# A change to a kernel

A Trainium2 kernel in raw Bass. Each change is traced through the code before it is run; then its result is given, and at the end why.

## The kernel

This version passes the check below. Parts that the changes do not touch are left out, as marked.

~~~python
from contextlib import ExitStack
import concourse.bass as bass
from concourse import mybir
from concourse.alu_op_type import AluOpType as ALU
F32 = mybir.dt.float32
F32R = mybir.dt.float32r
BF16 = mybir.dt.bfloat16
U32 = mybir.dt.uint32
ACT = mybir.ActivationFunctionType
AX_X = mybir.AxisListType.X
P = 128
T = 256
C = 128
H = 16
D = C // H
HEAD_ROWS = 4 * D
HEADS_IN_TILE = 3
SHIFT = HEADS_IN_TILE * HEAD_ROWS
ROWS = SHIFT + 2
HALF = H // 2
TILES = 3
GROUP = 4
GROUPS = H // GROUP
VW = 2 * D
EPS = 1e-5
NEG = -1.0e37
DMA = 16
LEAD = 5
# ... lines 29 to 38 left out
def known(eng, count):
    if not isinstance(count, int):
        eng.lower_val(count)
    return count
def attention(nc, x, ctx_t, g_x, w, x1, scratch):
    B = x.shape[0]
    TC = ctx_t.shape[2]
    CK = ctx_t.shape[1]
    NCH = -(-TC // P)
    TAIL = TC - (NCH - 1) * P
    STEPS = NCH + 2
    BSTEPS = STEPS * GROUPS
    NFULL = TC // 512
    REST = TC - NFULL * 512
    REST_W = REST + REST % 2
    SCALE = float(D) ** -0.5
    BANKS = 3
    assert BSTEPS % BANKS == 0 and GROUP * REST_W <= 512
    UNITS = [("cross", qt, i, kc) for qt in range(2) for i in range(GROUP) for kc in range(NFULL)]
    UNITS += [("cross_rest", qt, 0, 0) for qt in range(2)]
    UNITS += [("self", qt, i, 0) for qt in range(2) for i in (0, 2)]
    NU = len(UNITS)
    assert NU % BANKS == 0
    def units_at(pos):
        return range(NU * pos // STEPS, NU * (pos + 1) // STEPS)
    def target(j):
        s, pos = divmod(j + LEAD, STEPS)
        ahead, g = divmod(1 + s, GROUPS)
        return ahead, g, pos
    def in_half(g, i):
        h8 = GROUP * (g % 2) + i
        return g // 2, h8, h8 // HEADS_IN_TILE, h8 % HEADS_IN_TILE
    qs, kself_s, kx_s, ys = scratch["q"], scratch["kself"], scratch["kx"], scratch["y"]
    Wq, Wk, Wv, Wcq, Wp = w["Wq"], w["Wk"], w["Wv"], w["Wcq"], w["Wp"]
    with ExitStack() as ctx:
        def sb(name, shape, dt=F32):
            return ctx.enter_context(nc.sbuf_tensor(name, shape, dt))
        def psum(name, shape):
            return ctx.enter_context(nc.psum_tensor(name, shape, F32))
        def sem(name):
            return ctx.enter_context(nc.semaphore(name))
        wq_sb, wk_sb, wv_sb, wcq_sb, wp_sb = (sb(f"{n}_sb", [P, C]) for n in ("wq", "wk", "wv", "wcq", "wp"))
        wck_sb, wcv_sb = sb("wck_sb", [CK, C]), sb("wcv_sb", [CK - 1, C])
        bias_sb = sb("bias_sb", [P, 3])
        v_bias, bp_row = sb("v_bias", [P, 2, C]), sb("bp_row", [P, C])
        gate_in, gate = sb("gate_in", [P, 1]), sb("gate", [P, 1])
        ident = sb("ident", [P, P])
        ident_b = sb("ident_b", [P, P], BF16)
        mask_q = sb("mask_q", [P, 2, T], BF16)
        mask_k = sb("mask_k", [P, 2, T], BF16)
        minus_half = sb("minus_half", [P, 2])
        kx = [sb(f"kx{i}", [ROWS, TILES, TC], F32R) for i in range(2)]
        kself = [sb(f"kself{i}", [ROWS, TILES, T], F32R) for i in range(2)]
        qx = [sb(f"qx{i}", [ROWS, HALF, T], F32R) for i in range(2)]
        qself = [sb(f"qself{i}", [ROWS, HALF, T], F32R) for i in range(2)]
        v_all = sb("v_all", [P, STEPS, C])
        v_half = [sb(f"v_half{i}", [P, STEPS, HALF, VW]) for i in range(2)]
        x_in, xn, x_res = sb("x_in", [P, 2, C]), sb("xn", [P, 2, C]), sb("x_res", [P, 2, C])
        xn_t = sb("xn_t", [P, T])
        stats, joined, mean = sb("stats", [P, 2, 6]), sb("joined", [P, 2, 6]), sb("mean", [P, 2])
        var_eps, rstd = sb("var_eps", [P, 2]), sb("rstd", [P, 2])
        ctx_in = sb("ctx_in", [CK, TC])
        parts = sb("parts", [P, 3, 2, T], F32R)
        ck_parts = sb("ck_parts", [P, 2, TC], F32R)
        max_x = sb("max_x", [P, GROUP, 2, NFULL + 1])
        max_s = sb("max_s", [P, GROUP, 2])
        neg_max = sb("neg_max", [P, 2, GROUP * 2])
        shift = sb("shift", [P, 2, 2 * GROUP * 2], F32R)
        shift_t = sb("shift_t", [4 * GROUP * 2, P], F32R)
        probs = sb("probs", [P, 3, GROUP * T])
        y_raw = sb("y_raw", [P, 2, 2, T])
        y_in = sb("y_in", [P, 2, 2, T])
        y_rec, y_nrm = sb("y_rec", [P, 2, T]), sb("y_nrm", [P, 2, T])
        y_sum = sb("y_sum", [P, T])
        att = sb("att", [P, 2, C])
        x_new = sb("x_new", [P, 2, C])
        ps_s = psum("ps_s", [P, BANKS, 2, T])
        ps_a = psum("ps_a", [P, BANKS, 512])
        ps_m = psum("ps_m", [P, 512])
        ps_y = psum("ps_y", [P, 2, T])
        consts_in = sem("consts_in")
        zeroed = sem("zeroed")
        ones_set = sem("ones_set")
        masks_zero = sem("masks_zero")
        masks_set = sem("masks_set")
        gate_set = sem("gate_set")
        x_loaded = sem("x_loaded")
        ctx_loaded = sem("ctx_loaded")
        stats_done = sem("stats_done")
        joined_1, joined_2 = sem("joined_1"), sem("joined_2")
        eps_done = sem("eps_done")
        rstd_done = sem("rstd_done")
        xn_done = sem("xn_done")
        xnt_ps = sem("xnt_ps")
        xnt_done = sem("xnt_done")
        qk_ps = sem("qk_ps")
        qk_hi = sem("qk_hi")
        qk_lo = sem("qk_lo")
        cq_ps = sem("cq_ps")
        cq_hi = sem("cq_hi")
        cq_lo = sem("cq_lo")
        ck_ps = sem("ck_ps")
        ck_hi = sem("ck_hi")
        ck_lo = sem("ck_lo")
        cv_ps = sem("cv_ps")
        cv_done = sem("cv_done")
        v_ps = sem("v_ps")
        v_done = sem("v_done")
        qk_stored = sem("qk_stored")
        kx_stored = sem("kx_stored")
        half_in = [sem("half0_in"), sem("half1_in")]
        vhalf_done = [sem("vhalf0_done"), sem("vhalf1_done")]
        unit_ready = sem("unit_ready")
        unit_reduced = sem("unit_reduced")
        neg_done = sem("neg_done")
        shift_hi = sem("shift_hi")
        shift_lo = sem("shift_lo")
        shift_ps = sem("shift_ps")
        shift_t_done = sem("shift_t_done")
        shift_in = sem("shift_in")
        scores_ready = sem("scores_ready")
        exp_done = sem("exp_done")
        pv_done = sem("pv_done")
        y_copied = sem("y_copied")
        y_stored = [sem("y_stored_even"), sem("y_stored_odd")]
        y_loaded = sem("y_loaded")
        rec_done = sem("rec_done")
        nrm_done = sem("nrm_done")
        ysum_done = sem("ysum_done")
        xres_loaded = sem("xres_loaded")
        out_ps = sem("out_ps")
        att_done = sem("att_done")
        x1_done = sem("x1_done")
        x1_stored = sem("x1_stored")
        HALF_DMAS = 3 + 2 + 2 * HEADS_IN_TILE
        NCK = -(-TC // 512)
        NCV = -(-NCH // 4)
        N_CONST = 12
        J_LN, J_XN, J_XT, J_QK, J_CQ, J_REC, J_OUT = 2, 3, 4, 6, 8, 8, 12
        J_CK = [14, 16, 18, 20][:NCK]
        J_CV = [22, 24, 27, 29][:NCV]
        J_V = 31
        J_SHIFT = [STEPS * g + 10 for g in range(GROUPS)]
        block = ctx.enter_context(nc.Block())
        @block.sync
        def _(sp):
            def load_x(c):
                sp.wait_ge(masks_zero, 1)
                if not (isinstance(c, int) and c == 0):
                    sp.wait_ge(xn_done, c)
                sp.dma_start(x_in[:, :, :], x[c, :, :].rearrange("(t p) c -> p t c", p=P)).then_inc(x_loaded, DMA)
                sp.wait_ge(masks_zero, 1)
                if not (isinstance(c, int) and c == 0):
                    sp.wait_ge(cv_ps, c * NCV)
                sp.dma_start(ctx_in[:, :], ctx_t[c, :, :]).then_inc(ctx_loaded, DMA)
# ... lines 194 to 205 left out
            def store_k_parts(c):
                sp.wait_ge(masks_zero, 1)
                sp.wait_ge(ck_lo, (c + 1) * NCK)
                for a in range(2):
                    for b in range(2):
                        sp.dma_start(kx_s[c, :, a, b, :, :], ck_parts[:, b, :].bitcast(F32)).then_inc(kx_stored, DMA)
            def load_half(c, half):
                q_rows, k_rows = known(sp, (c + 1) * 12 * DMA), known(sp, (c + 1) * 4 * DMA)
                read = known(sp, 2 * (c - 1) * BSTEPS + (half + 1) * BSTEPS)
                sp.wait_ge(masks_zero, 1)
                sp.wait_ge(qk_stored, q_rows)
                sp.wait_ge(kx_stored, k_rows)
                if not (isinstance(c, int) and c == 0):
                    sp.wait_ge(scores_ready, read)
                h0 = half * HALF
                kxr = kx_s[c, h0:h0 + HALF].rearrange("h a b d n -> (h a b d) n")
                ksr = kself_s[c, h0:h0 + HALF].rearrange("h a b d n -> (h a b d) n")
                for g in range(TILES):
                    r0, r1 = g * SHIFT, min((g + 1) * SHIFT, HALF * HEAD_ROWS)
                    sp.dma_start(kx[half][0:r1 - r0, g, :].bitcast(F32), kxr[r0:r1, :]).then_inc(half_in[half], DMA)
                sp.dma_start(kself[half][0:SHIFT, 0:2, :].bitcast(F32),
                             ksr[0:2 * SHIFT, :].rearrange("(g r) n -> r g n", g=2)).then_inc(half_in[half], DMA)
                sp.dma_start(kself[half][0:HALF * HEAD_ROWS - 2 * SHIFT, 2, :].bitcast(F32),
                             ksr[2 * SHIFT:, :]).then_inc(half_in[half], DMA)
                for st, dst in enumerate((qself[half], qx[half])):
                    src = qs[c, st, h0:h0 + HALF].rearrange("h a b d n -> (a b d) h n")
                    for q in range(HEADS_IN_TILE):
                        sp.dma_start(dst[q * HEAD_ROWS:(q + 1) * HEAD_ROWS, q:HALF:HEADS_IN_TILE, :].bitcast(F32),
                                     src[:, q:HALF:HEADS_IN_TILE, :]).then_inc(half_in[half], DMA)
            def store_shift(s, g):
                sp.wait_ge(shift_t_done, s + 1)
                n = GROUP * 2
                for part in range(2):
                    for st, dst in enumerate((qx[g // 2], qself[g // 2])):
                        r = (part * 2 + st) * n
                        h0 = GROUP * (g % 2)
                        sp.dma_start(dst[SHIFT + part:SHIFT + part + 1, h0:h0 + GROUP, :].bitcast(F32),
                                     shift_t[r:r + n, :].bitcast(F32)).then_inc(shift_in, DMA)
            def store_y(b, g):
                copied = known(sp, GROUPS * b + g + 1)
                sp.wait_ge(masks_zero, 1)
                sp.wait_ge(y_copied, copied)
                for i in range(GROUP):
                    sp.dma_start(ys[b, :, GROUP * g + i, :, :].rearrange("s r q -> r s q"),
                                 y_raw[32 * i:32 * i + VW, g % 2, :, :]).then_inc(y_stored[g % 2], DMA)
            def load_y(b):
                stored = known(sp, (b + 1) * (GROUPS // 2) * GROUP * DMA)
                sp.wait_ge(masks_zero, 1)
                for even_odd in y_stored:
                    sp.wait_ge(even_odd, stored)
                for st in range(2):
                    for part in range(2):
                        sp.dma_start(y_in[:, st, part, :],
                                     ys[b, st, :, part * D:(part + 1) * D, :]
                                     ).then_inc(y_loaded, DMA)
                sp.dma_start(x_res[:, :, :], x[b, :, :].rearrange("(t p) c -> p t c", p=P)).then_inc(xres_loaded, DMA)
            def store_x1(b):
                sp.wait_ge(masks_zero, 1)
                sp.wait_ge(x1_done, b + 1)
                sp.dma_start(x1[b, :, :].rearrange("(t p) c -> p t c", p=P), x_new[:, :, :]).then_inc(x1_stored, DMA)
            def element(b, first, last):
                if not last:
                    load_x(b + 1)
                if not first:
                    load_half(b, 1)
                    store_y(b - 1, GROUPS - 1)
                    load_y(b - 1)
                if not last:
                    store_q_parts(b + 1)
                store_shift(GROUPS * b + 1, 1)
                if not first:
                    store_x1(b - 1)
                store_y(b, 0)
                if not last:
                    store_k_parts(b + 1)
                store_shift(GROUPS * b + 2, 2)
                store_y(b, 1)
                if not last:
                    load_half(b + 1, 0)
                store_shift(GROUPS * b + 3, 3)
                store_y(b, 2)
                if not last:
                    store_shift(GROUPS * b + 4, 0)
            load_x(0)
            for dst, src in ((wq_sb, Wq), (wk_sb, Wk), (wcq_sb, Wcq), (wv_sb, Wv), (wp_sb, Wp),
                             (wck_sb, w["Wck"]), (wcv_sb, w["Wcv"])):
                sp.dma_start(dst[:, :], src).then_inc(consts_in, DMA)
            sp.dma_start(bias_sb[:, :], w["qk_bias"]).then_inc(consts_in, DMA)
            for st, n in enumerate(("bcv", "bv")):
                sp.dma_start(v_bias[:, st, :], w[n].rearrange("(a n) -> a n", a=1).broadcast_to([P, C])).then_inc(consts_in, DMA)
            sp.dma_start(bp_row[:, :], w["bp"].rearrange("(a n) -> a n", a=1).broadcast_to([P, C])).then_inc(consts_in, DMA)
            sp.dma_start(gate_in[:, :], g_x.rearrange("(a n) -> a n", a=1).broadcast_to([P, 1])).then_inc(consts_in, DMA)
            store_q_parts(0)
            store_k_parts(0)
            sp.wait_ge(zeroed, 1)
            sp.wait_ge(ones_set, 1)
            load_half(0, 0)
            load_half(0, 1)
            store_shift(0, 0)
            element(0, True, False)
            with sp.Fori(1, B - 1) as b:
                element(b, False, False)
            element(B - 1, False, True)
            store_y(B - 1, GROUPS - 1)
            load_y(B - 1)
            store_x1(B - 1)
            sp.wait_ge(x1_stored, B * DMA)
        @block.tensor
        def _(pe):
            def scores(b, j, pair):
                g, t = divmod(j, STEPS)
                k = 2 * (BSTEPS * b + j) + pair
                if not (isinstance(k, int) and k < BANKS):
                    pe.wait_ge(exp_done, k - BANKS + 1)
                if t == 0 and pair == 0:
                    pe.wait_ge(shift_in, (GROUPS * b + g + 1) * 4 * DMA)
                out = ps_s[:, (2 * j + pair) % BANKS, :, :]
                own = t - NCH
                if own >= 0:
                    qs_ = slice(own * P, (own + 1) * P)
                    pe.matmul(out[:, :, qs_], ident_b[:, :], mask_k[:, own:own + 1, qs_].broadcast_to([P, 2, P]),
                              start=True, stop=False, skip_group_check=True)
                for i in (2 * pair, 2 * pair + 1):
                    half, h8, tile, _ = in_half(g, i)
                    if own < 0:
                        n = P if t < NCH - 1 else TAIL
                        mm = pe.matmul(out[0:n, i % 2, :], kx[half][:, tile, t * P:t * P + n],
                                       qx[half][:, h8, :], start=True, stop=True)
                    else:
                        mm = pe.matmul(out[:, i % 2, :], kself[half][:, tile, own * P:(own + 1) * P],
                                       qself[half][:, h8, :], start=False, stop=(i % 2 == 1), skip_group_check=True)
                mm.then_inc(scores_ready, 1)
            def unit(b, g, u):
                number = NU * (GROUPS * b + g) + u
                if not (isinstance(number, int) and number < BANKS):
                    pe.wait_ge(unit_reduced, number - BANKS + 1)
                kind, qt, i0, kc = UNITS[u]
                out = ps_a[:, u % BANKS, :]
                q = slice(qt * P, (qt + 1) * P)
                if kind == "cross":
                    half, h8, tile, _ = in_half(g, i0)
                    mm = pe.matmul(out, qx[half][0:SHIFT, h8, q], kx[half][0:SHIFT, tile, kc * 512:(kc + 1) * 512],
                                   start=True, stop=True)
                elif kind == "cross_rest":
                    for i in range(GROUP):
                        half, h8, tile, _ = in_half(g, i)
                        mm = pe.matmul(out[:, i * REST_W:(i + 1) * REST_W], qx[half][0:SHIFT, h8, q],
                                       kx[half][0:SHIFT, tile, TC - REST_W:TC], start=True, stop=True)
                else:
                    out = out.rearrange("p (i n) -> p i n", n=T)
                    pe.matmul(out[:, :, q], ident_b[:, :], mask_q[:, qt:qt + 1, q].broadcast_to([P, 2, P]),
                              start=True, stop=False, skip_group_check=True)
                    for i in (i0, i0 + 1):
                        half, h8, tile, _ = in_half(g, i)
                        mm = pe.matmul(out[:, i - i0, :], qself[half][0:SHIFT, h8, q],
                                       kself[half][0:SHIFT, tile, :], start=False, stop=(i == i0 + 1),
                                       skip_group_check=True)
                mm.then_inc(unit_ready, 1)
            def operands_here(b, g):
                if g % 2 == 0:
                    pe.wait_ge(half_in[g // 2], (b + 1) * HALF_DMAS * DMA)
            def pv(b, j):
                g, t = divmod(j, STEPS)
                pe.wait_ge(exp_done, 2 * (BSTEPS * b + j) + 2)
                if t == 0:
                    if not (isinstance(b, int) and GROUPS * b + g == 0):
                        pe.wait_ge(y_copied, GROUPS * b + g)
                    if g % 2 == 0:
                        pe.wait_ge(vhalf_done[g // 2], b + 1)
# ... lines 375 to 387 left out
            def shift_job(s):
                pe.wait_ge(shift_lo, s + 1)
                pe.transpose(ps_m[0:4 * GROUP * 2, 0:P], shift[:, :, :].rearrange("p a n -> p (a n)").bitcast(F32),
                             ident[:, :]).then_inc(shift_ps, 1)
            def xn_job(c):
                pe.wait_ge(xn_done, c + 1)
                if not (isinstance(c, int) and c == 0):
                    pe.wait_ge(shift_t_done, GROUPS * c - GROUPS + 1)
                for t in range(2):
                    mm = pe.transpose(ps_m[:, t * P:(t + 1) * P], xn[:, t, :], ident[:, :])
                mm.then_inc(xnt_ps, 1)
            def qk_job(c):
                pe.wait_ge(xnt_done, c + 1)
                pe.matmul(ps_m[:, 0:T], wq_sb[:, :], xn_t[:, :], start=True, stop=True)
                pe.matmul(ps_m[:, T:2 * T], wk_sb[:, :], xn_t[:, :], start=True, stop=True).then_inc(qk_ps, 1)
            def cq_job(c):
                pe.wait_ge(qk_lo, c + 1)
                pe.matmul(ps_m[:, 0:T], wcq_sb[:, :], xn_t[:, :], start=True, stop=True).then_inc(cq_ps, 1)
            def ck_job(c, n):
                if n > 0:
                    pe.wait_ge(ck_lo, c * NCK + n)
                else:
                    pe.wait_ge(cq_lo, c + 1)
                    pe.wait_ge(ctx_loaded, (c + 1) * DMA)
                k0, k1 = n * 512, min((n + 1) * 512, TC)
                pe.matmul(ps_m[:, 0:k1 - k0], wck_sb[:, :], ctx_in[:, k0:k1], start=True, stop=True).then_inc(ck_ps, 1)
            def cv_job(c, n):
                if n > 0:
                    pe.wait_ge(cv_done, c * NCV + n)
                else:
                    pe.wait_ge(ck_lo, (c + 1) * NCK)
                for ch in range(4 * n, min(4 * n + 4, NCH)):
                    k = P if ch < NCH - 1 else TAIL
                    mm = pe.matmul(ps_m[0:k, (ch - 4 * n) * C:(ch - 4 * n + 1) * C], ctx_in[0:CK - 1, ch * P:ch * P + k],
                                   wcv_sb[:, :], start=True, stop=True)
                mm.then_inc(cv_ps, 1)
            def v_job(c):
                pe.wait_ge(cv_done, (c + 1) * NCV)
                for t in range(2):
                    mm = pe.matmul(ps_m[:, t * C:(t + 1) * C], xn_t[:, t * P:(t + 1) * P], wv_sb[:, :],
                                   start=True, stop=True)
                mm.then_inc(v_ps, 1)
            def out_job(b):
                pe.wait_ge(ysum_done, b + 1)
                for t in range(2):
                    mm = pe.matmul(ps_m[:, t * C:(t + 1) * C], y_sum[:, t * P:(t + 1) * P], wp_sb[:, :],
                                   start=True, stop=True)
                mm.then_inc(out_ps, 1)
            def element(b, first, last):
                for j in range(BSTEPS):
                    ahead, g, pos = target(j)
                    mine = [] if last and ahead else list(units_at(pos))
                    for pair in range(2):
                        if j + 1 < BSTEPS:
                            scores(b, j + 1, pair)
                        elif not last:
                            scores(b + 1, 0, pair)
                        if mine and pos == 0 and pair == 0:
                            operands_here(b + ahead, g)
                        if mine:
                            unit(b + ahead, g, mine[pair])
                    if not last:
                        if j == J_XT:
                            xn_job(b + 1)
                        if j == J_QK:
                            qk_job(b + 1)
                        if j == J_CQ:
                            cq_job(b + 1)
                        if j in J_CK:
                            if j == J_CK[0] and not first:
                                pe.wait_ge(att_done, b)
                            if j in J_CK[:1]:
                                pe.wait_ge(shift_t_done, GROUPS * b + 2)
                            ck_job(b + 1, J_CK.index(j))
                        if j in J_CV:
                            if j == J_CV[2]:
                                pe.wait_ge(shift_t_done, GROUPS * b + 3)
                            cv_job(b + 1, J_CV.index(j))
                        if j == J_V:
                            v_job(b + 1)
                    if j == J_OUT and not first:
                        pe.wait_ge(shift_t_done, GROUPS * b + 2)
                        out_job(b - 1)
                    if j in J_SHIFT and not (last and j == J_SHIFT[-1]):
                        k = J_SHIFT.index(j)
                        if k == 0 and not last:
                            pe.wait_ge(cq_lo, b + 2)
                        if k == 0 and last:
                            pe.wait_ge(shift_t_done, GROUPS * b + 1)
                        if k == 1 and not last:
                            pe.wait_ge(cv_done, (b + 1) * NCV + 2)
                        if k == 1 and last:
                            pe.wait_ge(att_done, b)
                        if k == 2 and not last:
                            pe.wait_ge(v_done, b + 2)
                        if k == 2 and last or k == 3:
                            pe.wait_ge(shift_t_done, GROUPS * b + k + 1)
                        shift_job(GROUPS * b + 1 + k)
                    pv(b, j)
            pe.wait_ge(consts_in, N_CONST * DMA)
            pe.wait_ge(masks_set, 4)
            xn_job(0)
            qk_job(0)
            cq_job(0)
            for n in range(NCK):
                ck_job(0, n)
            for n in range(NCV):
                cv_job(0, n)
            v_job(0)
            pe.wait_ge(ones_set, 1)
            operands_here(0, 0)
            for u in range(NU):
                unit(0, 0, u)
            pe.wait_ge(v_done, 1)
            shift_job(0)
            for pos in range(LEAD):
                for u in units_at(pos):
                    unit(0, 1, u)
            scores(0, 0, 0)
            scores(0, 0, 1)
            element(0, True, False)
            with pe.Fori(1, B - 1) as b:
                element(b, False, False)
            element(B - 1, False, True)
            pe.wait_ge(shift_t_done, GROUPS * B)
            out_job(B - 1)
        @block.scalar
        def _(act):
            def exp(b, j):
                g, t = divmod(j, STEPS)
                if not (isinstance(b, int) and BSTEPS * b + j < 3):
                    act.wait_ge(pv_done, BSTEPS * b + j - 2)
                n = TAIL if t == NCH - 1 else P
                q0 = P if t == NCH + 1 else 0
                dst = probs[0:n, j % 3, :].rearrange("p (i q) -> p i q", q=T)
                for pair in range(2):
                    act.wait_ge(scores_ready, 2 * (BSTEPS * b + j) + pair + 1)
                    act.activation(dst[:, 2 * pair:2 * pair + 2, q0:T], ps_s[0:n, (2 * j + pair) % BANKS, :, q0:T],
                                   ACT.Exp, scale=SCALE).then_inc(exp_done, 1)
            def copy_y(b, g):
                act.wait_ge(pv_done, BSTEPS * b + (g + 1) * STEPS)
                if not (isinstance(b, int) and GROUPS * b + g < 2):
                    act.wait_ge(y_stored[g % 2], (GROUPS // 2 * b + g // 2) * GROUP * DMA)
                act.activation(y_raw[:, g % 2, :, :], ps_y[:, :, :], ACT.Copy).then_inc(y_copied, 1)
            def xnt(c):
                act.wait_ge(xnt_ps, c + 1)
                if not (isinstance(c, int) and c == 0):
                    act.wait_ge(v_ps, c)
                act.activation(xn_t[:, :], ps_m[:, 0:T], ACT.Copy).then_inc(xnt_done, 1)
            def qk(c):
                act.wait_ge(qk_ps, c + 1)
                if not (isinstance(c, int) and c == 0):
                    act.wait_ge(qk_stored, c * 12 * DMA)
                for i in range(2):
                    a = act.activation(parts[:, i, 0, :], ps_m[:, i * T:(i + 1) * T], ACT.Identity, bias=bias_sb[:, i:i + 1])
                a.then_inc(qk_hi, 1)
            def cq(c):
                act.wait_ge(cq_ps, c + 1)
                act.activation(parts[:, 2, 0, :], ps_m[:, 0:T], ACT.Identity, bias=bias_sb[:, 2:3]).then_inc(cq_hi, 1)
            def ck(c, n):
                act.wait_ge(ck_ps, c * NCK + n + 1)
                if n == 0 and not (isinstance(c, int) and c == 0):
                    act.wait_ge(kx_stored, c * 4 * DMA)
                k0, k1 = n * 512, min((n + 1) * 512, TC)
                act.activation(ck_parts[:, 0, k0:k1], ps_m[:, 0:k1 - k0], ACT.Copy).then_inc(ck_hi, 1)
            def cv(c, n):
                act.wait_ge(cv_ps, c * NCV + n + 1)
                if n == 0 and not (isinstance(c, int) and c == 0):
                    act.wait_ge(vhalf_done[1], c)
                full = min(4 * n + 4, NCH - 1) - 4 * n
                a = None
                if full > 0:
                    a = act.activation(v_all[:, 4 * n:4 * n + full, :],
                                       ps_m[:, 0:full * C].rearrange("p (a c) -> p a c", c=C), ACT.Copy)
                if 4 * n + 4 >= NCH:
                    a = act.activation(v_all[0:TAIL, NCH - 1, :], ps_m[0:TAIL, full * C:(full + 1) * C], ACT.Copy)
                a.then_inc(cv_done, 1)
            def shift_rows(s):
                act.wait_ge(shift_ps, s + 1)
                if not (isinstance(s, int) and s == 0):
                    act.wait_ge(shift_in, s * 4 * DMA)
                act.activation(shift_t[:, :], ps_m[0:4 * GROUP * 2, 0:P], ACT.Copy).then_inc(shift_t_done, 1)
            def element(b, first, last):
                for j in range(BSTEPS):
                    if j + 1 < BSTEPS:
                        exp(b, j + 1)
                    elif not last:
                        exp(b + 1, 0)
                    if j % STEPS == STEPS - 1:
                        copy_y(b, j // STEPS)
                    if not last:
                        if j == J_XT:
                            xnt(b + 1)
                        if j == J_QK:
                            qk(b + 1)
                        if j == J_CQ:
                            cq(b + 1)
                        if j in J_CK:
                            ck(b + 1, J_CK.index(j))
                        if j in J_CV:
                            cv(b + 1, J_CV.index(j))
                    if j in J_SHIFT and not (last and j == J_SHIFT[-1]):
                        shift_rows(GROUPS * b + 1 + J_SHIFT.index(j))
# ... lines 591 to 595 left out
            for n in range(NCK):
                ck(0, n)
            act.wait_ge(zeroed, 1)
            for n in range(NCV):
                cv(0, n)
# ... lines 601 to 607 left out
        def _(dve):
# ... lines 609 to 633 left out
            def ln_stats(c):
                dve.wait_ge(x_loaded, (c + 1) * DMA)
                for t in range(2):
                    a = nc.vector.bn_stats(stats[:, t, :], x_in[:, t, :])
                a.then_inc(stats_done, 1)
                dve.wait_ge(stats_done, c + 1)
                join_stats(nc, dve, stats, joined, mean, var_eps, joined_1, joined_2, eps_done, c)
            def ln_apply(c):
                dve.wait_ge(rstd_done, c + 1)
                for t in range(2):
                    a = nc.vector.tensor_scalar(xn[:, t, :], x_in[:, t, :], mean[:, t:t + 1], rstd[:, t:t + 1],
                                                ALU.subtract, ALU.mult)
                a.then_inc(xn_done, 1)
            def lo_part(out_lo, hi, src, bias):
                return nc.vector.scalar_tensor_tensor(out_lo, src, bias, hi.bitcast(F32), ALU.add, ALU.subtract)
            def qk(c):
                dve.wait_ge(qk_hi, c + 1)
                for i in range(2):
                    a = lo_part(parts[:, i, 1, :], parts[:, i, 0, :], ps_m[:, i * T:(i + 1) * T], bias_sb[:, i:i + 1])
                a.then_inc(qk_lo, 1)
            def cq(c):
                dve.wait_ge(cq_hi, c + 1)
                lo_part(parts[:, 2, 1, :], parts[:, 2, 0, :], ps_m[:, 0:T], bias_sb[:, 2:3]).then_inc(cq_lo, 1)
            def ck(c, n):
                dve.wait_ge(ck_hi, c * NCK + n + 1)
                k0, k1 = n * 512, min((n + 1) * 512, TC)
                nc.vector.tensor_tensor(ck_parts[:, 1, k0:k1], ps_m[:, 0:k1 - k0], ck_parts[:, 0, k0:k1].bitcast(F32),
                                        ALU.subtract).then_inc(ck_lo, 1)
            def v(c):
                dve.wait_ge(v_ps, c + 1)
                if not (isinstance(c, int) and c == 0):
                    dve.wait_ge(vhalf_done[1], c)
                nc.vector.tensor_copy(v_all[:, NCH:NCH + 2, :],
                                      ps_m[:, 0:2 * C].rearrange("p (a c) -> p a c", c=C)).then_inc(v_done, 1)
            def reciprocals(b):
                dve.wait_ge(y_loaded, (b + 1) * 4 * DMA)
                if not (isinstance(b, int) and b == 0):
                    dve.wait_ge(nrm_done, b)
                nc.vector.reciprocal(y_rec[:, :, :], y_in[:, :, 1, :]).then_inc(rec_done, 1)
            def residual(b):
                dve.wait_ge(out_ps, b + 1)
                dve.wait_ge(xres_loaded, (b + 1) * DMA)
                nc.vector.tensor_tensor(att[:, :, :], ps_m[:, 0:2 * C].rearrange("p (a c) -> p a c", c=C),
                                        bp_row[:, :].rearrange("p (a c) -> p a c", a=1).broadcast_to([P, 2, C]),
                                        ALU.add).then_inc(att_done, 1)
                dve.wait_ge(att_done, b + 1)
                if not (isinstance(b, int) and b == 0):
                    dve.wait_ge(x1_stored, b * DMA)
                nc.vector.scalar_tensor_tensor(x_new[:, :, :], att[:, :, :], gate[:, 0:1], x_res[:, :, :],
                                               ALU.mult, ALU.add).then_inc(x1_done, 1)
            def element(b, first, last):
                for j in range(BSTEPS):
                    ahead, g, pos = target(j)
                    if not (last and ahead):
                        for u in units_at(pos):
                            reduce_unit(b + ahead, g, u)
                        if pos == STEPS - 1:
                            shift_parts(b + ahead, g)
                    if not last:
                        if j == J_LN:
                            ln_stats(b + 1)
                        if j == J_XN:
                            ln_apply(b + 1)
                        if j == J_QK + 1:
                            qk(b + 1)
                        if j == J_CQ + 1:
                            cq(b + 1)
                        if j - 1 in J_CK:
                            ck(b + 1, J_CK.index(j - 1))
                        if j == J_V + 1:
                            v(b + 1)
                    if not first:
                        if j == J_REC:
                            reciprocals(b - 1)
                        if j == J_OUT + 1:
                            residual(b - 1)
            ln_stats(0)
            ln_apply(0)
            nc.vector.memset(ps_y[:, :, :], 0.0)
            nc.vector.memset(v_all[64:P, NCH - 1, :], 0.0)
            for i in range(2):
                nc.vector.memset(kx[i][64:ROWS, TILES - 1, :].bitcast(F32), 0.0)
                nc.vector.memset(kself[i][64:ROWS, TILES - 1, :].bitcast(F32), 0.0)
                nc.vector.memset(qx[i][:, :, :].bitcast(F32), 0.0)
                a = nc.vector.memset(qself[i][:, :, :].bitcast(F32), 0.0)
            a.then_inc(zeroed, 1)
            dve.wait_ge(zeroed, 1)
            for i in range(2):
                nc.vector.memset(kx[i][SHIFT:ROWS, :, :].bitcast(F32), 1.0)
                a = nc.vector.memset(kself[i][SHIFT:ROWS, :, :].bitcast(F32), 1.0)
            a.then_inc(ones_set, 1)
            dve.wait_ge(consts_in, N_CONST * DMA)
            qk(0)
            cq(0)
            for n in range(NCK):
                ck(0, n)
            v(0)
            for u in range(NU):
                reduce_unit(0, 0, u)
            shift_parts(0, 0)
            for pos in range(LEAD):
                for u in units_at(pos):
                    reduce_unit(0, 1, u)
            dve.wait_ge(gate_set, 1)
            element(0, True, False)
            with dve.Fori(1, B - 1) as b:
                element(b, False, False)
            element(B - 1, False, True)
            reciprocals(B - 1)
            residual(B - 1)
        @block.gpsimd
        def _(pool):
            def fill_v_half(b, half):
                pool.wait_ge(cv_done, (b + 1) * NCV)
                pool.wait_ge(v_done, b + 1)
                if not (isinstance(b, int) and b == 0):
                    pool.wait_ge(pv_done, (b - 1) * BSTEPS + (half + 1) * (BSTEPS // 2))
                for st, (n0, n1) in enumerate(((0, NCH), (NCH, NCH + 2))):
                    src = v_all[:, n0:n1, half * HALF * D:(half + 1) * HALF * D].rearrange("p n (h d) -> p n h d", d=D)
                    bias = v_bias[:, st:st + 1, half * HALF * D:(half + 1) * HALF * D].rearrange("p n (h d) -> p n h d", d=D)
                    a = nc.gpsimd.tensor_tensor(v_half[half][:, n0:n1, :, 0:D], src,
                                                bias.broadcast_to([P, n1 - n0, HALF, D]), ALU.add)
                a.then_inc(vhalf_done[half], 1)
            def rstd_of(c):
                pool.wait_ge(eps_done, c + 1)
                nc.gpsimd.tensor_tensor(rstd[:, :], var_eps[:, :], minus_half[:, :], ALU.pow).then_inc(rstd_done, 1)
            def normalise(b):
                pool.wait_ge(rec_done, b + 1)
                nc.gpsimd.tensor_tensor(y_nrm[:, :, :], y_in[:, :, 0, :], y_rec[:, :, :], ALU.mult).then_inc(nrm_done, 1)
                pool.wait_ge(nrm_done, b + 1)
                if not (isinstance(b, int) and b == 0):
                    pool.wait_ge(out_ps, b)
                nc.gpsimd.tensor_tensor(y_sum[:, :], y_nrm[:, 0, :], y_nrm[:, 1, :], ALU.add).then_inc(ysum_done, 1)
            def element(b, first, last):
                if not first:
                    fill_v_half(b, 1)
                if not last:
                    rstd_of(b + 1)
                if not first:
                    normalise(b - 1)
                if not last:
                    fill_v_half(b + 1, 0)
            nc.gpsimd.memset(minus_half[:, :], -0.5).then_inc(masks_zero, 1)
            pool.wait_ge(masks_zero, 1)
            rstd_of(0)
            for m in (ident, ident_b):
                nc.gpsimd.memset(m[:, :], 0.0).then_inc(masks_zero, 1)
            for m in (mask_q, mask_k):
                nc.gpsimd.memset(m[:, :, :], 0.0).then_inc(masks_zero, 1)
            pool.wait_ge(masks_zero, 5)
            for m in (ident, ident_b):
                nc.gpsimd.affine_select(out=m[:, :], in_=m[:, :], compare_op=ALU.not_equal, fill=1.0, base=0,
                                        pattern=[[-1, P]], channel_multiplier=1).then_inc(masks_set, 1)
            nc.gpsimd.affine_select(out=mask_q[:, :, :], in_=mask_q[:, :, :], compare_op=ALU.is_ge, fill=NEG, base=0,
                                    pattern=[[P, 2], [-1, T]], channel_multiplier=1).then_inc(masks_set, 1)
            nc.gpsimd.affine_select(out=mask_k[:, :, :], in_=mask_k[:, :, :], compare_op=ALU.is_ge, fill=NEG, base=0,
                                    pattern=[[-P, 2], [1, T]], channel_multiplier=-1).then_inc(masks_set, 1)
            for i in range(2):
                nc.gpsimd.memset(v_half[i][:, :, :, D:VW], 1.0)
            pool.wait_ge(zeroed, 1)
            pool.wait_ge(consts_in, N_CONST * DMA)
            fill_v_half(0, 0)
            fill_v_half(0, 1)
            element(0, True, False)
            with pool.Fori(1, B - 1) as b:
                element(b, False, False)
            element(B - 1, False, True)
            normalise(B - 1)
def experts(nc, x1, g_f, w, out):
    R = x1.shape[0]
    E, _, HID = w["w1"].shape
    TR = 512
    NT = R // TR
    SUB = TR // P
    M = HID // P
    NE = E + 1
    RING_H = 3
    RING_O = 3
    assert NE * M % RING_H == 0
    with ExitStack() as ctx:
        def sb(name, shape, dt=F32):
            return ctx.enter_context(nc.sbuf_tensor(name, shape, dt))
        def psum(name, shape):
            return ctx.enter_context(nc.psum_tensor(name, shape, F32))
        def sem(name):
            return ctx.enter_context(nc.semaphore(name))
        up_w, down_w = sb("up_w", [P, NE, HID]), sb("down_w", [P, E, M, C])
        up_hi, up_lo = sb("up_hi", [P, NE, HID], F32R), sb("up_lo", [P, NE, HID], F32R)
        down_hi, down_lo = sb("down_hi", [P, E, M, C], F32R), sb("down_lo", [P, E, M, C], F32R)
        up_b = sb("up_b", [P, NE, M])
        rw2_sb = sb("rw2_sb", [P, M, E])
        rb2_row = sb("rb2_row", [P, E])
        b2_sb = sb("b2_sb", [2 * E, C])
        gate_in, gate = sb("fgate_in", [P, 1]), sb("fgate", [P, 1])
        ident = sb("fident", [P, P])
        select = sb("select", [2 * E, E, P], F32R)
        expert_no = sb("expert_no", [P, E])
        minus_half = sb("fminus_half", [P, SUB])
        x_in = sb("fx_in", [P, 2, SUB, C])
        xn = sb("fxn", [P, SUB, C])
        x_hi, x_lo = sb("x_hi", [P, 2, TR], F32R), sb("x_lo", [P, 2, TR], F32R)
        stats, joined, mean = sb("fstats", [P, SUB, 6]), sb("fjoined", [P, SUB, 6]), sb("fmean", [P, SUB])
        var_eps, rstd = sb("fvar_eps", [P, SUB]), sb("frstd", [P, SUB])
        hid = sb("hid", [P, 2, M, TR])
        hid_hi, hid_lo = sb("hid_hi", [P, 2, M, TR], F32R), sb("hid_lo", [P, 2, M, TR], F32R)
        logits = sb("logits", [P, SUB, E])
        best = sb("best", [P, SUB, 8])
        best_at = sb("best_at", [P, SUB, 8], U32)
        best_no = sb("best_no", [P, SUB, 2])
        diff = sb("diff", [P, SUB])
        half_tanh = sb("half_tanh", [P, SUB])
        prob = sb("prob", [P, 2, SUB])
        pick = sb("pick", [P, 2, SUB, E])
        gates = sb("gates", [P, SUB, E])
        gate_parts = sb("gate_parts", [P, SUB, 2, E], F32R)
        gates_t = sb("gates_t", [2 * E, TR], F32R)
        spread = sb("spread", [P, 2, TR])
        weighed = sb("weighed", [P, 2, TR])
        acc = sb("acc", [P, TR])
        y = sb("fy", [P, 2, SUB, C])
        ps_h = psum("ps_h", [P, RING_H, TR])
        ps_o = psum("ps_o", [P, RING_O, TR])
        ps_t = psum("ps_t", [P, TR])
        ps_g = psum("ps_g", [P, TR])
        w_in = sem("w_in")
        w_loaded = [sem(f"w_loaded{e}") for e in range(NE)]
        w_hi_act, w_hi_pool = sem("w_hi_by_scalar"), sem("w_hi_by_gpsimd")
        w_split = sem("w_split")
        small_set = sem("small_set")
# ... lines 863 to 881 left out
        N_W = 6
        block = ctx.enter_context(nc.Block())
        def first_tile(r):
            return isinstance(r, int) and r == 0
        def hidden_slot(slot, e):
            return (slot * NE + e) % 2
        @block.sync
        def _(sp):
            def load(r, slot):
                sp.dma_start(x_in[:, slot, :, :], x1[bass.ds(r * TR, TR), :].rearrange("(t p) c -> p t c", p=P)
                             ).then_inc(x_loaded[slot], DMA)
            def store(r, slot):
                sp.wait_ge(w_in, N_W * DMA)
                sp.wait_ge(y_done, r + 1)
                sp.dma_start(out[bass.ds(r * TR, TR), :].rearrange("(t p) c -> p t c", p=P), y[:, slot, :, :]
                             ).then_inc(y_stored[slot], DMA)
# ... lines 898 to 922 left out
            def transpose_x(r):
                pe.wait_ge(xn_done, r + 1)
                if not first_tile(r):
                    pe.wait_ge(gates_t_done, r)
                for t in range(SUB):
                    mm = pe.transpose(ps_t[:, t * P:(t + 1) * P], xn[:, t, :], ident[:, :])
                mm.then_inc(xnt_ps, 1)
# ... lines 930 to 940 left out
            def router_down(r, slot):
                pe.wait_ge(silu_done, (NE * r + 1) * M)
                for t in range(SUB):
                    for m in range(M):
                        mm = pe.matmul(ps_t[:, t * E:(t + 1) * E],
                                       hid[:, hidden_slot(slot, 0), m, t * P:(t + 1) * P],
                                       rw2_sb[:, m, :], start=(m == 0), stop=(m == M - 1))
                mm.then_inc(logits_ps, 1)
# ... lines 949 to 961 left out
            def transpose_gates(r):
                pe.wait_ge(gates_lo, r + 1)
                for t in range(SUB):
                    mm = pe.transpose(ps_t[0:2 * E, t * P:(t + 1) * P],
                                      gate_parts[:, t, :, :].rearrange("p a e -> p (a e)").bitcast(F32), ident[:, :])
                mm.then_inc(gates_ps, 1)
            def spread_gates(r, e):
                if e == 1:
                    pe.wait_ge(gates_t_done, r + 1)
                    if not first_tile(r):
                        pe.wait_ge(y_done, r)
                else:
                    pe.wait_ge(spread_done, E * r + e - 1)
                pe.matmul(ps_g[:, :], select[:, e - 1, :], gates_t[:, :], start=True, stop=True).then_inc(spread_ps, 1)
            def turn_output(r):
                pe.wait_ge(added, (E - 1) * (r + 1))
                for t in range(SUB):
                    rows = slice(t * P, (t + 1) * P)
                    pe.matmul(ps_g[:, rows], acc[:, rows], ident[:, :], start=True, stop=False)
                    mm = pe.matmul(ps_g[:, rows], gates_t[:, rows].bitcast(F32), b2_sb[:, :], start=False, stop=True)
                mm.then_inc(out_ps, 1)
# ... lines 983 to 1025 left out
            def weights_hi(e):
                act.wait_ge(w_loaded[e], (1 if e == 0 else 2) * DMA)
                a = act.activation(up_hi[:, e, :], up_w[:, e, :], ACT.Copy)
                if e > 0:
                    a = act.activation(down_hi[:, e - 1, :, :], down_w[:, e - 1, :, :], ACT.Copy)
                a.then_inc(w_hi_act, 1)
            def x_parts_hi(r, slot):
                act.wait_ge(xnt_ps, r + 1)
                if not (isinstance(r, int) and r < 2):
                    act.wait_ge(up_ready, NE * M * (r - 1))
                act.activation(x_hi[:, slot, :], ps_t[:, :], ACT.Copy).then_inc(x_hi_done, 1)
# ... lines 1037 to 1045 left out
            def hidden_hi(r, slot, e, m):
                act.wait_ge(silu_done, (NE * r + e) * M + m + 1)
                hs = hidden_slot(slot, e)
                act.activation(hid_hi[:, hs, m, :], hid[:, hs, m, :], ACT.Copy).then_inc(hid_hi_done, 1)
            def copy_gates_t(r):
                act.wait_ge(gates_ps, r + 1)
                if not first_tile(r):
                    act.wait_ge(out_ps, r)
                act.activation(gates_t[:, :], ps_t[0:2 * E, :], ACT.Copy).then_inc(gates_t_done, 1)
            def copy_spread(r, e):
                n = E * r + e
                act.wait_ge(spread_ps, n)
                if not (isinstance(n, int) and n < 3):
                    act.wait_ge(weighed_done, n - 2)
                act.activation(spread[:, e % 2, :], ps_g[:, :], ACT.Copy).then_inc(spread_done, 1)
# ... lines 1061 to 1100 left out
        def _(dve):
# ... lines 1102 to 1111 left out
            def row_stats(pair, slot):
                r = 2 * pair + slot
                dve.wait_ge(x_loaded[slot], (pair + 1) * DMA)
                for t in range(SUB):
                    a = nc.vector.bn_stats(stats[:, t, :], x_in[:, slot, t, :])
                a.then_inc(stats_done, 1)
            def join(r):
                dve.wait_ge(stats_done, r + 1)
                join_stats(nc, dve, stats, joined, mean, var_eps, joined_1, joined_2, eps_done, r)
# ... lines 1121 to 1128 left out
            def x_parts_lo(r, slot):
                dve.wait_ge(x_hi_done, r + 1)
                nc.vector.tensor_tensor(x_lo[:, slot, :], ps_t[:, :], x_hi[:, slot, :].bitcast(F32), ALU.subtract
                                        ).then_inc(x_lo_done, 1)
            def hidden_lo(r, slot, e, m):
                dve.wait_ge(hid_hi_done, (E * r + e - 1) * M + m + 1)
                hs = hidden_slot(slot, e)
                nc.vector.tensor_tensor(hid_lo[:, hs, m, :], hid[:, hs, m, :], hid_hi[:, hs, m, :].bitcast(F32),
                                        ALU.subtract).then_inc(hid_lo_done, 1)
# ... lines 1138 to 1188 left out
            def finish(pair, slot):
                dve.wait_ge(out_ps, 2 * pair + slot + 1)
                if not (isinstance(pair, int) and pair == 0):
                    dve.wait_ge(y_stored[slot], pair * DMA)
                nc.vector.scalar_tensor_tensor(y[:, slot, :, :], ps_g[:, :].rearrange("p (t c) -> p t c", c=C),
                                               gate[:, 0:1], x_in[:, slot, :, :], ALU.mult, ALU.add).then_inc(y_done, 1)
# ... lines 1195 to 1256 left out
            finish(NT // 2 - 1, 1)
        @block.gpsimd
        def _(pool):
            nc.gpsimd.memset(minus_half[:, :], -0.5)
            nc.gpsimd.memset(ident[:, :], 0.0).then_inc(ident_set, 1)
            pool.wait_ge(ident_set, 1)
            nc.gpsimd.affine_select(out=ident[:, :], in_=ident[:, :], compare_op=ALU.not_equal, fill=1.0, base=0,
                                    pattern=[[-1, P]], channel_multiplier=1).then_inc(ident_set, 1)
            def rstd_of(r):
                pool.wait_ge(eps_done, r + 1)
                nc.gpsimd.tensor_tensor(rstd[:, :], var_eps[:, :], minus_half[:, :], ALU.pow).then_inc(rstd_done, 1)
            rstd_of(0)
            for e in range(2, NE):
                pool.wait_ge(w_loaded[e], 2 * DMA)
                nc.gpsimd.tensor_copy(up_hi[:, e, :], up_w[:, e, :])
                nc.gpsimd.tensor_copy(down_hi[:, e - 1, :, :], down_w[:, e - 1, :, :]).then_inc(w_hi_pool, 1)
            with pool.Fori(1, NT) as r:
                rstd_of(r)
def build(nc, a, out):
    B, _, _ = a["x"].shape
    TC = a["ctx_t"].shape[2]
    scratch = {
        "q": nc.dram_tensor("q_rows", [B, 2, H, 2, 2, D, T], F32, kind="Internal").ap(),
        "kself": nc.dram_tensor("kself_rows", [B, H, 2, 2, D, T], F32, kind="Internal").ap(),
        "kx": nc.dram_tensor("kx_rows", [B, H, 2, 2, D, TC], F32, kind="Internal").ap(),
        "y": nc.dram_tensor("y_rows", [B, 2, H, VW, T], F32, kind="Internal").ap(),
    }
    x1 = nc.dram_tensor("x1", [B, T, C], F32, kind="Internal").ap()
# ... lines 1285 to 1288 left out
def kernel(**inputs):
# ... lines 1290 to 1302 left out
    for n, v in i.items():
        v = np.ascontiguousarray(v)
        arrays[f"in_{n}"] = v
        aps[n] = nc.dram_tensor(f"in_{n}", v.shape, _mybir.dt.from_np(v.dtype), kind="ExternalInput").ap()
    out = nc.dram_tensor("out", i["x"].shape, _mybir.dt.from_np(i["x"].dtype), kind="ExternalOutput").ap()
# ... lines 1308 to 1311 left out
~~~

## The check

Each version is built for the chip and then run in the instruction-level simulator with its race detector on. The run must end, and the outputs must be finite and agree with the reference within bounds. A version can fail by a data race, a semaphore race, a deadlock, NaN or inf, wrong values, a read of memory that it has not written, or a refusal by the build. The simulator fills memory that was never written with NaN and refuses most reads of bytes that still belong to an earlier tile.

## Change 1, to the kernel above

~~~diff
--- before.py
+++ after.py
@@ -119,6 +119,7 @@
         consts_in = sem("consts_in")
         zeroed = sem("zeroed")
         ones_set = sem("ones_set")
+        half1_zeroed, half1_set = sem("half1_zeroed"), sem("half1_set")
         masks_zero = sem("masks_zero")
         masks_set = sem("masks_set")
         gate_set = sem("gate_set")
@@ -300,6 +301,7 @@
             sp.wait_ge(zeroed, 1)
             sp.wait_ge(ones_set, 1)
             load_half(0, 0)
+            sp.wait_ge(half1_set, 2)
             load_half(0, 1)
             store_shift(0, 0)
             element(0, True, False)
@@ -495,6 +497,7 @@
                 cv_job(0, n)
             v_job(0)
             pe.wait_ge(ones_set, 1)
+            pe.wait_ge(half1_set, 2)
             operands_here(0, 0)
             for u in range(NU):
                 unit(0, 0, u)
@@ -711,21 +714,20 @@
             ln_apply(0)
             nc.vector.memset(ps_y[:, :, :], 0.0)
             nc.vector.memset(v_all[64:P, NCH - 1, :], 0.0)
-            for i in range(2):
-                nc.vector.memset(kx[i][64:ROWS, TILES - 1, :].bitcast(F32), 0.0)
-                nc.vector.memset(kself[i][64:ROWS, TILES - 1, :].bitcast(F32), 0.0)
-                nc.vector.memset(qx[i][:, :, :].bitcast(F32), 0.0)
-                a = nc.vector.memset(qself[i][:, :, :].bitcast(F32), 0.0)
-            a.then_inc(zeroed, 1)
+            nc.vector.memset(qx[0][:, :, :].bitcast(F32), 0.0)
+            nc.vector.memset(qself[0][:, :, :].bitcast(F32), 0.0)
+            nc.vector.memset(kself[0][64:ROWS, TILES - 1, :].bitcast(F32), 0.0)
+            nc.vector.memset(kx[0][64:ROWS, TILES - 1, :].bitcast(F32), 0.0).then_inc(zeroed, 1)
             dve.wait_ge(zeroed, 1)
-            for i in range(2):
-                nc.vector.memset(kx[i][SHIFT:ROWS, :, :].bitcast(F32), 1.0)
-                a = nc.vector.memset(kself[i][SHIFT:ROWS, :, :].bitcast(F32), 1.0)
-            a.then_inc(ones_set, 1)
             dve.wait_ge(consts_in, N_CONST * DMA)
             qk(0)
+            nc.vector.memset(kself[0][SHIFT:ROWS, :, :].bitcast(F32), 1.0)
             cq(0)
             for n in range(NCK):
+                if n < TILES:
+                    a = nc.vector.memset(kx[0][SHIFT:ROWS, n, :].bitcast(F32), 1.0)
+                if n == TILES - 1:
+                    a.then_inc(ones_set, 1)
                 ck(0, n)
             v(0)
             for u in range(NU):
@@ -788,6 +790,15 @@
                                     pattern=[[P, 2], [-1, T]], channel_multiplier=1).then_inc(masks_set, 1)
             nc.gpsimd.affine_select(out=mask_k[:, :, :], in_=mask_k[:, :, :], compare_op=ALU.is_ge, fill=NEG, base=0,
                                     pattern=[[-P, 2], [1, T]], channel_multiplier=-1).then_inc(masks_set, 1)
+            nc.gpsimd.memset(qx[1][:, :, :].bitcast(F32), 0.0)
+            nc.gpsimd.memset(qself[1][:, :, :].bitcast(F32), 0.0).then_inc(half1_zeroed, 1)
+            pool.wait_ge(half1_zeroed, 1)
+            nc.gpsimd.memset(kself[1][64:ROWS, TILES - 1, :].bitcast(F32), 0.0)
+            nc.gpsimd.memset(kx[1][64:ROWS, TILES - 1, :].bitcast(F32), 0.0).then_inc(half1_zeroed, 1)
+            pool.wait_ge(half1_zeroed, 2)
+            nc.gpsimd.memset(kself[1][SHIFT:ROWS, :, :].bitcast(F32), 1.0).then_inc(half1_set, 1)
+            nc.gpsimd.memset(kx[1][SHIFT:ROWS, :, :].bitcast(F32), 1.0).then_inc(half1_set, 1)
+            pool.wait_ge(half1_set, 2)
             for i in range(2):
                 nc.gpsimd.memset(v_half[i][:, :, :, D:VW], 1.0)
             pool.wait_ge(zeroed, 1)
~~~

### Trace

1. The hunks in order:
 - Semaphores: `half1_zeroed` and `half1_set` are added.
 - SP queue: `sp.wait_ge(half1_set, 2)` goes between `load_half(0, 0)` and `load_half(0, 1)`.
 - PE queue: `pe.wait_ge(half1_set, 2)` goes after `pe.wait_ge(ones_set, 1)`.
 - DVE: only half 0 of `qx`, `qself`, `kself`, `kx` is zeroed. The ones in rows 96:98 are spread between `qk(0)`, `cq(0)` and the `ck(0, n)` trips.
 - Pool: the zero and one memsets of half 1 move here, after the `affine_select` calls.

2. Sizes. `D = 8`, `HEAD_ROWS = 32`, `SHIFT = 96`, `ROWS = 98`, `TILES = 3`. TC is not printed, but the asserts pin it. `BSTEPS % 3 == 0` with `GROUPS = 4` needs NCH + 2 divisible by 3. `NU = 8*NFULL + 2 + 4` divisible by 3 needs NFULL divisible by 3. `J_CV[2]` is used, so NCV >= 3 and NCH >= 9; NCV and NCK have at most four job positions for the later elements. Hence NFULL = 3. `GROUP * REST_W <= 512` gives REST <= 128, so TC lies in 1536 to 1664. NCH is 12 or 13, and the STEPS rule leaves 13. So TC is 1537 to 1664, NCK = 4, NCV = 4, STEPS = 15.

3. Is `ones_set` incremented at all, and once? The loop `for n in range(NCK)` runs n = 0, 1, 2, 3. At n = 0, 1, 2 a `kx[0][SHIFT:ROWS, n, :]` memset is issued, and at n = 2 `a.then_inc(ones_set, 1)` fires, with `a` the tile 2 memset. Trip 3 does neither. The count reaches 1 and all three tiles are covered. With NCK below 3 it would never fire, which step 2 excludes.

4. Can moving `ones_set` later make a cycle? Before the increment DVE passes `qk(0)` (wait `qk_hi` 1), `cq(0)` (`cq_hi` 1), `ck(0,0)` and `ck(0,1)` (`ck_hi` 1 and 2).
 - PE issues `xn_job(0)` through `v_job(0)` before its `ones_set` wait; those jobs need `xn_done`, `xnt_done`, `qk_lo`, `cq_lo`, `ck_lo`, `ctx_loaded`, `cv_done`.
 - `ck_job(0, 1)` needs `ck_lo >= 1`, from DVE's `ck(0,0)`, which precedes the increment. `ck_job(0, 3)` needs `ck_lo >= 3`, from DVE's third trip, which only waits on `ck_hi`.
 - ACT's `ck(0, n)` trips wait on `ck_ps`. Its `act.wait_ge(zeroed, 1)` is met early by DVE. The scalar start lines just before are left out; the printed waits do not involve `ones_set`.
 - SP waits on `ones_set` only after `store_k_parts(0)`, which needs `ck_lo >= 4`, later in DVE's queue than the increment. DVE needs nothing from SP beyond `consts_in` and `x_loaded`, issued before the stores.
 No edge leads back.

5. Does `zeroed` still cover what its waiters rely on? DVE order is `ps_y`, `v_all`, `qx[0]`, `qself[0]`, `kself[0]`, `kx[0]` with the increment on the last. The Trainium skill calls the VectorE queue strict FIFO, and says a held-or-drained next op does not start until the pipe empties; completions therefore run in queue order. ACT's `cv` into `v_all` and SP's loads of half 0 are behind `zeroed`. Pool's `fill_v_half(0, 0)` keeps its own `zeroed` wait and does not touch half 1 of the q and k operands.

6. Zero then one in the same bytes, half 0: `kself[0][64:98, 2]` and `kx[0][64:98, 2]` are zeroed, then rows 96:98 set to 1.0. `dve.wait_ge(zeroed, 1)` lies between, so both overwrites are ordered. The `kself[0]` memset carries no increment, but it precedes the `kx[0]` memset that raises `ones_set` on the same FIFO, with several waited instructions between.

7. Could the half 0 ones meet the DMAs of `load_half(0, 0)`? These write rows 0:96 of tiles 0 and 1 and rows 0:64 of tile 2, so the rows are disjoint, and SP passes `ones_set` first anyway.

8. Half 1 on Pool, values by hand. `qx[1]` memset, then `qself[1]` with `half1_zeroed` to 1; wait 1. `kself[1]` zeros, then `kx[1]` zeros to 2; wait 2. `kself[1]` ones put `half1_set` at 1, `kx[1]` ones at 2; wait 2. Each wait asks for the full count so far, and all increments come from one engine, so no other increment can meet it.

9. Two of these memsets, `qx[1]` and the `kself[1]` zeros, carry no increment of their own. Is their end implied? The skill warns that consecutive Pool instructions are no barrier between Q7 cores: core k starts N+1 once its own share of N is done. Yet an instruction completes only when all eight cores signal, and each core has by then finished its share of N. So completion of `qself[1]` implies completion of `qx[1]`, and likewise `kx[1]` zeros imply `kself[1]` zeros. The overlap of zeros and ones in rows 96:98 of tile 2 additionally has the explicit wait for 2. The cross-core hazard concerns reading another core's partitions, and a memset reads nothing.

10. Who touches half 1 first? SP's `load_half(0, 1)` comes after `sp.wait_ge(half1_set, 2)` and writes `kx[1]`, `kself[1]`, `qself[1]`, `qx[1]`. Its internal waits do not replace that one, but it stands directly before. `load_half(0, 0)` writes only index 0. `store_shift(0, 0)` goes to `qx[0]`; `qx[1]` is first reached with g = 2, far later on the same queue. PE reads half 1 first in units for g = 2, after both its own `half1_set` wait and `operands_here` on `half_in[1]`. No access escapes.

11. Does Pool reach its memsets without a circular wait? It passes `masks_zero`, `rstd_of(0)` (needs `eps_done` from DVE's `ln_stats(0)`) and the masks, all before. `masks_set` reaches 4 before the new code, so PE's start does not depend on it. The SP and PE waits on `half1_set` therefore end. `fill_v_half` comes later than before, but its consumers wait on `vhalf_done`.

12. Are the new operands legal? Pool memsets go to SBUF only, fp32 through `bitcast(F32)`, starting at partitions 0, 64 and 96 with 98, 34 and 2 rows, the same starts DVE used. No PSUM operand is involved. Two semaphores add to well under a hundred, against the 256 on the core, of which some are reserved. No SBUF is added.

13. Does any read find unwritten bytes? `scores` reads 98 rows: rows 0:96 of tiles 0 and 1 by DMA, tile 2 rows 64:96 zeroed, rows 96:98 ones. `qx` and `qself` are zeroed whole, then head rows and shift rows are loaded. Both halves match the former state. `reduce_unit` and `shift_parts` are left out, but the change leaves their inputs as they were.

14. Weighing: no fault followed from any step. The riskiest access is the write of `qx[1]` by `load_half(0, 1)` over the un-incremented Pool memset; it closes with `sp.wait_ge(half1_set, 2)`, behind Pool's own `half1_zeroed` waits. The next is the `ones_set` increment inside the loop, closed by NCK = 4. The forecast is that the version passes.

Verdict before the run: it passes the check (chance of passing: 91 in 100).

### Result

The version passed the check.

## Why change 1 passed

A near version failed with a data race:

~~~text
RaceCondition: Serialization hazard (Pool instruction with Q7 core 4 writing SBUF partitions 64-79 then Pool instruction with Q7 core 0 writing SBUF partitions 64-79): the earlier instruction is Pool instruction #17 and engine Pool is only synchronized with Pool instructions through #11 when the current instruction issues; two Q7 cores both reading, or both writing, the same 16 SBUF partitions at the same time can corrupt data and hang the Pool engine (seen on trn2 hardware). Make the Pool engine wait for the earlier instruction's completion before it issues the current one.
Earlier instruction:
I-7589 :  PL Memset out=[dt.float32@qself1_set:[[2048, 98], [1, 2048]]] mode=Const constant=0 
[cut]
~~~

From that version to this one:

~~~diff
--- before.py
+++ after.py
@@ -792,10 +792,12 @@
                                     pattern=[[-P, 2], [1, T]], channel_multiplier=-1).then_inc(masks_set, 1)
             nc.gpsimd.memset(qx[1][:, :, :].bitcast(F32), 0.0)
-            nc.gpsimd.memset(qself[1][:, :, :].bitcast(F32), 0.0)
+            nc.gpsimd.memset(qself[1][:, :, :].bitcast(F32), 0.0).then_inc(half1_zeroed, 1)
+            pool.wait_ge(half1_zeroed, 1)
             nc.gpsimd.memset(kself[1][64:ROWS, TILES - 1, :].bitcast(F32), 0.0)
             nc.gpsimd.memset(kx[1][64:ROWS, TILES - 1, :].bitcast(F32), 0.0).then_inc(half1_zeroed, 1)
-            pool.wait_ge(half1_zeroed, 1)
+            pool.wait_ge(half1_zeroed, 2)
             nc.gpsimd.memset(kself[1][SHIFT:ROWS, :, :].bitcast(F32), 1.0).then_inc(half1_set, 1)
             nc.gpsimd.memset(kx[1][SHIFT:ROWS, :, :].bitcast(F32), 1.0).then_inc(half1_set, 1)
+            pool.wait_ge(half1_set, 2)
             for i in range(2):
                 nc.gpsimd.memset(v_half[i][:, :, :, D:VW], 1.0)
~~~

The weak place is the run of Pool memsets whose operands start at partitions 0, 64 and 96. The rule comes from the message: two Q7 cores must not write the same 16 SBUF partitions at once, whatever tensor or byte is meant. Cores are counted from the operand's start. `qself[1]` starts at 0, so core 4 writes 64-79; `kself[1][64:ROWS, ...]` starts at 64, so core 0 writes 64-79.

The near version had no wait between these two, and the message names exactly cores 4 and 0 on 64-79, with `qself1_set` as the earlier instruction; the later one is cut off, likely the `kself[1]` zero memset. Here `.then_inc(half1_zeroed, 1)` and `pool.wait_ge(half1_zeroed, 1)` order them.

The same shift occurs twice more. Zeros from 64 put core 2 on 96-97, ones from 96 put core 0 there: `pool.wait_ge(half1_zeroed, 2)` keeps the order the near version had with count 1. The `v_half` memsets start at 0, core 6 on 96-111: `pool.wait_ge(half1_set, 2)` was added for that. That this last pair would be refused without the wait is not run.

On a chip. No chip run of this version is shown, and a pass in the simulator leaves that open.

The trace in hindsight. The forecast was right, but the deciding Pool hazard was dismissed. Step 9 is false at "The cross-core hazard concerns reading another core's partitions, and a memset reads nothing": the message refuses two cores both writing the same 16 partitions, and here memsets with starts 0, 64, 96 and then 0 change the core on 64-79 and 96-97. Step 8 listed the waits that close this, yet credited them only with exact counts. Step 14 therefore named the wrong riskiest access; it is the `kself[1]` zero memset after `qself[1]`.

The recounts hold: `STEPS` 15, `NCK` 4, `NCV` 4, `ones_set` once at n = 2. The pass settles, for the simulator, the doubts about deadlock and unwritten rows. Step 4 partly rested on left-out ACT lines, step 13 on `reduce_unit` and `shift_parts`.

To carry over. When memsets move to Pool, compare the start partitions of neighbouring Pool instructions: if they differ and the partitions overlap, even in different tensors and with writes only, look for a wait on the earlier one's completion between them.
